# A change to a kernel

A Trainium2 kernel in raw Bass. Each change is traced through the code before it is run; then its result is given, and at the end why.

## The inputs

From the reference program:

~~~python
kernel_name = 'mk_gnn_ffn_d1_gnn_r8_162dd4'
~~~

The reference program's inputs, by name, type and shape:

~~~text
x: float32 [1250, 768]
src: int32 [21250]
dst: int32 [21250]
L0_gnn_W1: float32 [768, 2048]
L0_gnn_att_src1: float32 [4, 512]
L0_gnn_att_dst1: float32 [4, 512]
L0_gnn_b1: float32 [2048]
L0_gnn_W2: float32 [2048, 768]
L0_gnn_att_src2: float32 [1, 768]
L0_gnn_att_dst2: float32 [1, 768]
L0_gnn_b2: float32 [768]
L0_ffn_Wr: float32 [768, 8]
L0_ffn_w1: float32 [8, 768, 384]
L0_ffn_w3: float32 [8, 768, 384]
L0_ffn_w2: float32 [8, 384, 768]
L0_ffn_s1: float32 [768, 384]
L0_ffn_s3: float32 [768, 384]
L0_ffn_s2: float32 [384, 768]
~~~

## The kernel

This version passes the check below. Parts that the changes do not touch are left out, as marked.

~~~python
from contextlib import ExitStack
import numpy as np
import concourse.bass as bass
from concourse import mybir
ALU = mybir.AluOpType
ACT = mybir.ActivationFunctionType
AX = mybir.AxisListType
F32 = mybir.dt.float32
F16 = mybir.dt.float16
BF16 = mybir.dt.bfloat16
I32 = mybir.dt.int32
U32 = mybir.dt.uint32
SX = 64.0
SW = 1024.0
SA = 256.0
# ... lines 16 to 18 left out
def build(nc, x, src, dst, W1, as1, ad1, b1, W2, as2, ad2, b2, Wr, w1, w3, w2, s1, s3, s2, out):
    N, D = x.shape
    NE = src.shape[0]
    H, C = as1.shape
    E, _, INNER = w1.shape
    T = 125
    NT = N // T
    KD = D // 128
    CH = C // 128
    NCH = H * CH
# ... lines 29 to 54 left out
    selfs = [sorted({(c * DC) // T, (c * DC + DC - 1) // T}) for c in range(GC)]
    jobs = [[("e", t) for t in range(*window[c])] + [("s", t) for t in selfs[c]] for c in range(GC)]
# ... lines 57 to 62 stand in the diff
    def at(off, shape, dt):
        names[0] += 1
        return nc.alloc_sbuf_tensor_at(f"sb{names[0]}", list(shape), dt, offset=BASE + off)
    o_ct, o_p, o_h, o_e = 0, 25024, 75040, 116000
    CT = at(o_ct, [T, NT, N], F16)
# ... lines 68 to 73 stand in the diff
    EQ = at(o_h + 20480 + 4096, [85, 2, 2 * T], I32)
    EG = at(o_h + 20480 + 6144, [85, 2, 2 * T], F32)
# ... lines 76 to 84 left out
    XTR = at(o, [128, 3, 2, KD, T], F16); o += 9024
    W1S = at(o, [128, KD, 2, C], F16); o += 12288
    WST = at(o, [128, 2, D], F32); o += 6144
# ... lines 88 to 93 left out
    AR1 = at(o, [T, 2, C], F32); o += 4096
# ... lines 95 to 105 left out
    HT0 = at(o_e, [128, 2, NCH, T], F16)
# ... lines 107 to 112 left out
    X2 = at(o_w2s, [T, NT, D], F32)
    B2R = at(o_w2s + 30720, [T, D], F32)
    X2T = at(o_e, [128, 2, KD, N], F16)
# ... lines 116 to 125 left out
    BS = at(183040, [T, NT, 2, 6], F32)
# ... lines 127 to 150 left out
    LG = small([T, NT, E], F32)
# ... lines 152 to 171 left out
    SD = small([T, NT], F32)
# ... lines 173 to 195 left out
    WRS = mid([128, KD, 2, E], F16)
    WRG = mid([128, KD, E], F32)
    MV = mid([T, NT, 2], F32)
    assert o <= 207008, o
    BS1 = at(o_h + 20480 + 14336, [T, NT, 2, 6], F32)
    MV1 = at(o_h + 20480 + 15360, [T, NT, 2], F32)
    def dram(name, shape, dt):
        return nc.dram_tensor(name, list(shape), dt, kind="Internal").ap()
    XTD = dram("xt_d", [NT, 128, 2 * KD * T], F16)
# ... lines 205 to 207 left out
    H1D = dram("h1_d", [NT, 128, 2, NCH, T], F16)
# ... lines 209 to 211 left out
    with ctx:
        PS = ctx.enter_context(nc.psum_tensor("PS", [128, 8, 512], F32))
# ... lines 214 to 221 left out
                :, :, 0:5 * (T + 1)].rearrange("p a (i n) -> p a i n", n=T + 1)[:, :, :, 0:T]
        def sem(name):
# ... lines 224 to 230 stand in the diff
        s_dve = sem("dve_step")
        s_act = sem("act_step")
        s_keys = sem("keys_made")
        s_var = sem("variance_made")
        s_sd = sem("deviation_made")
        s_xn = sem("x_normalised")
# ... lines 237 to 240 left out
        s_wst = [sem(f"weights_in_slot{b}") for b in range(2)]
        s_wh = sem("weight_hi_made")
        s_wl = sem("weight_slot_used")
# ... lines 244 to 294 left out
        s_a2r = sem("al2_part_added")
        s_w2g = [sem(f"w2_in_slot{b}") for b in range(3)]
        s_w2h = sem("w2_hi")
        s_w2l = sem("w2_lo")
        s_ht = [sem(f"h1_loaded{b}") for b in range(2)]
        s_pj2 = sem("projection2_done")
        s_h2h = sem("h2_hi")
        s_h2l = sem("h2_lo")
        s_xb = sem("x_plus_bias")
        s_at2 = sem("attention2_done")
        s_x2 = sem("x2_made")
# ... lines 306 to 309 left out
        s_x2lo = sem("x2T_lo")
        s_wrl = sem("router_loaded")
        s_lg = sem("logits_done")
        s_lgm = sem("logits_shifted")
# ... lines 314 to 316 left out
        s_wgl = sem("ffn_weights_lo")
# ... lines 318 to 348 left out
        block = ctx.enter_context(nc.Block())
# ... lines 350 to 363 stand in the diff
        HALF = 2304
# ... lines 365 to 368 left out
        @block.sync
# ... lines 370 to 383 stand in the diff
                load_w1_rows(h, range(KD))
            def load_al(h):
                if h:
                    sp.wait_ge(s_hl, NT * h)
                sp.dma_start(AR1[:, 0, :], as1[h:h + 1, :].to_broadcast([T, C])).then_inc(s_arep, 16)
                sp.dma_start(AR1[:, 1, :], ad1[h:h + 1, :].to_broadcast([T, C])).then_inc(s_arep, 16)
            def load_w1_rows(h, ks):
                for k in ks:
                    load_w(w1_use(h, k), W1[128 * k:128 * k + 128, C * h:C * h + C])
# ... lines 393 to 397 left out
            def load_xt(h, i):
                v = NT + NT * h + i
                if v - 3 < NT:
                    sp.wait_ge(s_xts[v % 3], slot_uses(v - 3))
                else:
                    sp.wait_ge(s_proj, v - 3 - NT + 1)
                if h == 0:
                    sp.wait_ge(s_xts[i % 3], slot_uses(i))
                sp.dma_start(XTR[:, v % 3].rearrange("p a k n -> p (a k n)"), XTD[i]).then_inc(s_xts[v % 3], 16)
            def load_v2(ch):
                if ch >= 3:
# ... lines 409 to 421 stand in the diff
                load_xt(0, i)
                load_v2(3 + i)
            for ch in range(3 + NT, NCH):
# ... lines 425 to 444 left out
            def store_h1(h, c):
                g = CH * h + c
                sp.wait_ge(s_y6, 3 * (g + 1))
                for part in range(2):
                    sp.dma_start(H1D[:, :, part, g, :].rearrange("j p n -> p j n"),
                                 H1O[:, g % 2, part, :].rearrange("p (j n) -> p j n", n=T)
                                 ).then_inc(s_h1s[g % 2], 16)
            sp.wait_ge(s_vp, 2 * NCH)
            chain_row(0)
            load_w1(1)
            for i in range(3):
                load_xt(1, i)
# ... lines 457 to 464 stand in the diff
                    sp.wait_ge(s_w2l, ch - 2)
                u = NCH + ch
                sp.dma_start(W2G[u % 3][:, :], W2[128 * ch:128 * ch + 128, :]).then_inc(s_w2g[u % 3], 16)
            for h in range(H):
# ... lines 469 to 479 left out
                if h + 2 < H:
                    load_al(h + 2)
                    load_w1_rows(h + 2, range(2))
                if h + 1 == H:
                    sp.wait_ge(s_h1s[0], 32 * CH * (H - 1) // 2)
                    sp.wait_ge(s_h1s[1], 32 * CH * (H - 1) // 2)
                    sp.dma_start(HT0[:, :, 0:NCH - CH, :], H1D[0, :, :, 0:NCH - CH, :]).then_inc(s_a2v, 16)
                store_h1(h, 0)
                if h + 2 < H:
                    load_w1_rows(h + 2, range(2, 4))
# ... lines 490 to 495 left out
                if h + 2 < H:
                    load_w1_rows(h + 2, range(4, KD))
                    for i in range(3):
                        load_xt(h + 2, i)
# ... lines 500 to 503 left out
                if h + 1 == H:
                    for ch in range(11, NCH):
                        load_w2(ch)
                store_h1(h, 3)
                if h + 2 < H:
                    for i in range(3, NT):
                        load_xt(h + 2, i)
            def load_ht(j):
                if j == 0:
                    for b in range(2):
                        sp.wait_ge(s_h1s[b], 16 * NCH)
                    sp.dma_start(HT0[:, :, NCH - CH:NCH, :], H1D[0, :, :, NCH - CH:NCH, :]).then_inc(s_ht[0], 16)
                    return
                if j == 1:
                    sp.wait_ge(s_a2, NCH)
                if j >= 3:
                    sp.wait_ge(s_pj2, j - 1)
                sp.dma_start(HT[j % 2][:, :, :, :].rearrange("p a c n -> p (a c n)"),
# ... lines 522 to 532 stand in the diff
            load_masks(H, 4)
            chain_shift(H)
            for j in range(4, NT):
                load_ht(j)
            sp.wait_ge(s_pj2, NT)
            sp.dma_start(B2R[:, :], b2.rearrange("(o d) -> o d", o=1).to_broadcast([T, D])).then_inc(s_bias, 16)
            for j in range(NT):
                sp.dma_start(X2[:, j, :], x[T * j:T * j + T, :]).then_inc(x2_in[j][0], 16)
# ... lines 541 to 557 left out
            def load_ffn(n):
                for q in range(3):
                    sp.wait_ge(s_wgh, 3 * (n - 1) + q + 1)
                    sp.wait_ge(s_wgl, 3 * (n - 1) + q + 1)
# ... lines 562 to 571 left out
            for j in range(NT):
                sp.wait_ge(s_gl, j + 1)
                sp.dma_start(out[T * j:T * j + T, :], X2[:, j, :]).then_inc(s_fin, 16)
            sp.wait_ge(s_fin, 16 * NT)
        @block.gpsimd
        def _(pool):
            made = [0]
            def link(ins):
                made[0] += 1
                ins.then_inc(s_const, 1)
                pool.wait_ge(s_const, made[0])
# ... lines 583 to 600 left out
            def p_lo(h, i):
                q = NT * h + i
                pool.wait_ge(s_p5, q + 1)
                nc.gpsimd.tensor_tensor(P[:, i, 1, :], tmp(h, i)[0][:, :], P[:, i, 0, :], ALU.subtract
                                        ).then_inc(s_p6, 1)
            def h1_lo(h, c, b):
                g = CH * h + c
# ... lines 608 to 613 left out
                nc.gpsimd.tensor_tensor(H1O[:, g % 2, 1, lo:lo + n], YB[:, y % 3, 0:n],
                                        H1O[:, g % 2, 0, lo:lo + n], ALU.subtract).then_inc(s_y6, 1)
            pool.wait_ge(s_a2v, 32)
            for ch in range(NCH):
                pool.wait_ge(s_w2g[ch % 3], 16 * (ch // 3 + 1))
                for a in range(2):
                    k = 2 * ch + a
# ... lines 621 to 626 stand in the diff
                for c in range(CH):
                    if c == CH - 1 and h + 1 < H:
# ... lines 629 to 638 left out
            for j in range(NT):
                pool.wait_ge(*x2_in[j])
                nc.gpsimd.tensor_tensor(X2[:, j, :], X2[:, j, :], B2R[:, :], ALU.add).then_inc(s_xb, 1)
# ... lines 642 to 653 left out
            def act_lo(n, dst, src_, hi):
                pool.wait_ge(s_ah, n + 1)
                nc.gpsimd.tensor_tensor(dst, src_, hi, ALU.subtract).then_inc(s_alo, 1)
# ... lines 657 to 660 left out
            for j in range(NT):
                pool.wait_ge(s_sdc, j + 1)
                nc.gpsimd.tensor_tensor(X2[:, j, :], X2[:, j, :], YO[:, j % 2, :], ALU.add).then_inc(s_sdr, 1)
# ... lines 664 to 696 left out
            for q in range(GRN // 3):
                pool.wait_ge(s_wgl, 3 * E + q + 1)
# ... lines 699 to 712 left out
                    bounds_check=E * SLOTS - 1, oob_is_err=False,
                ).then_inc(last_in[j][0], 16)
# ... lines 715 to 730 stand in the diff
                    act.wait_ge(s_att, 5 * (h - 1))
                A(HB[h % 2][:, i, 0, :], PS[0:T, 6 + i % 2, :], ACT.Copy, scale=1.0 / SW).then_inc(s_hh, 1)
            def v2_sum(k):
                act.wait_ge(s_vp, k + 1)
                A(VP[k % 2][:, :], VP[k % 2][:, :], ACT.Copy, scale=SW, accum_out=V2F[:, k // 2, k % 2:k % 2 + 1]
                  ).then_inc(s_va, 1)
            for i in range(NT):
# ... lines 738 to 741 left out
                A(XTR[:, i % 3, 0].rearrange("p (a k) n -> p a (k n)", a=2), PS[:, b:b + 2, 0:375],
                  ACT.Copy).then_inc(s_xth, 1)
                if 4 <= i < 4 + KD:
                    w1_hi(0, (i - 4,))
            k = 0
            for i in range(NT):
                h_hi(0, i)
                while k * NT < 2 * NCH * (i + 1):
                    v2_sum(k)
                    k += 1
            w1_hi(1, range(KD))
            act.sem_inc(s_ce, 1)
            with act.Fori(0, NC // GC) as g:
                for c in range(GC):
                    act.wait_ge(s_cm, 1 + g * NJ + sum(len(j) for j in jobs[:c + 1]))
                    A(CT[:, :, bass.ds((GC * g + c) * DC, DC)],
                      PS[0:T, c, 0:KC].rearrange("p (i n) -> p i n", n=DC), ACT.Copy,
                      accum_out=CS[:, bass.ds(GC * g + c, 1)]).then_inc(s_ce, 1)
            def p_branch(h, i):
# ... lines 761 to 766 left out
                A(tmp(h, i)[0][:, :], ROW[:, 1, :], ACT.Identity, bias=ALF[:, h, i:i + 1]).then_inc(s_p1, 1)
            def p_exp(h, i):
                q = NT * h + i
                act.wait_ge(s_p2, q + 1)
                A(tmp(h, i)[0][:, :], tmp(h, i)[0][:, :], ACT.Exp).then_inc(s_p3, 1)
            def p_hi(h, i):
# ... lines 773 to 780 left out
                A(P[:, i, 0, :], tmp(h, i)[0][:, :], ACT.Copy).then_inc(s_p5, 1)
# ... lines 782 to 801 left out
            def y_hi(h, c, b):
# ... lines 803 to 809 left out
                A(H1O[:, g % 2, 0, lo:lo + n], YB[:, y % 3, 0:n], ACT.Copy).then_inc(s_y5, 1)
            def w2_hi(ch):
# ... lines 812 to 815 left out
                A(W2S[ch][:, 0, :], W2G[u % 3][:, :], ACT.Copy, scale=SW).then_inc(s_w2h, 1)
            for j in range(NT):
# ... lines 818 to 821 left out
                A(MSK[:, j % 2, :].rearrange("p (a i n) -> p a i n", a=2, n=T), blocks16(PH, T, 2 * (j % 3)),
                  ACT.Relu, bias=1.0, scale=-1.0).then_inc(s_act, 1)
                act.wait_ge(s_act, j + 1)
                A(MSK[:, j % 2, :], MSK[:, j % 2, :], ACT.Copy, scale=NEG).then_inc(s_mm, 1)
# ... lines 826 to 831 left out
            for h in range(H):
                for c in range(CH):
# ... lines 834 to 846 left out
                if h + 1 < H:
                    for i in range(NPRE, NT + NPRE):
                        if h + 2 < H:
                            h_hi(h + 2, i - NPRE)
                        if i < NT + 2:
                            p_step(h + 1, i)
            def h2_hi(j):
                act.wait_ge(s_pj2, j + 1)
                b = 2 * (j % 2)
                A(H2[j][:, 0, 0:D].rearrange("p (a n) -> p a n", a=2), PS[0:T, b:b + 2, 0:DH], ACT.Copy,
                  scale=1.0 / SW).then_inc(s_h2h, 1)
            act.wait_ge(s_w2l, NCH)
            for i in range(NT + 2):
# ... lines 860 to 862 left out
            def x2t_hi(i):
                act.wait_ge(s_x2t, i + 1)
                b = 2 * (i % 2)
                A(X2T[:, 0, :, T * i:T * i + T].rearrange("p (a k) n -> p a k n", a=2),
                  PS[:, b:b + 2, 0:375].rearrange("p a (k n) -> p a k n", n=T), ACT.Copy).then_inc(s_x2h, 1)
# ... lines 868 to 874 stand in the diff
            def ffn_hi(n, q):
# ... lines 876 to 883 left out
                A(WS[n % 2][:, 0, HALF * q:HALF * q + HALF], (WG0 if n == 0 and q < 2 else WG)[:, HALF * q:HALF * q + HALF], ACT.Copy,
                  scale=SW).then_inc(s_wgh, 1)
# ... lines 886 to 889 left out
            act.wait_ge(s_lgm, 1)
            A(LG[:, :, :], LG[:, :, :], ACT.Exp).then_inc(s_pe, 1)
            def silu(n, w):
# ... lines 893 to 895 left out
                A(SG[:, n % 2, 0:w], PS[:, 6, 0:w], ACT.Silu, scale=1.0 / (SX * SW)).then_inc(s_sg, 1)
            def act_hi(n, dst_, w):
                act.wait_ge(s_gx, n + 1)
                A(dst_, SG[:, n % 2, 0:w], ACT.Copy).then_inc(s_ah, 1)
# ... lines 900 to 905 left out
            for j in range(NT):
# ... lines 907 to 909 left out
                A(YO[:, j % 2, :].rearrange("p (a n) -> p a n", a=2), PS[0:T, 6:8, 0:DH], ACT.Copy,
                  scale=1.0 / (SA * SW)).then_inc(s_sdc, 1)
            def xg_hi(g):
# ... lines 913 to 917 left out
                A(XGT[e % 2][:, 0, :, SC * c:SC * c + SC].rearrange("p (a k) n -> p a k n", a=2),
                  PS[:, b:b + 2, 0:3 * SC].rearrange("p a (k n) -> p a k n", n=SC), ACT.Copy).then_inc(s_xgh, 1)
            def y_out(g):
# ... lines 921 to 927 left out
                A(YO[0:SC, g % 2, :].rearrange("p (a n) -> p a n", a=2), PS[0:SC, b:b + 2, 0:DH], ACT.Copy,
                  scale=1.0 / (SA * SW)).then_inc(s_yo, 1)
# ... lines 930 to 948 left out
        def _(dve):
            V = nc.vector
            made = [0]
            def link(ins):
                made[0] += 1
                ins.then_inc(s_dve, 1)
                dve.wait_ge(s_dve, made[0])
# ... lines 956 to 964 left out
            dve.wait_ge(s_const, 15)
# ... lines 966 to 971 left out
            def norm(X, BSt, MVt, tiles, turn):
                for i in tiles:
                    for a in range(2):
                        V.bn_stats(BSt[:, i, a, :], X[:, i, DH * a:DH * a + DH]).then_inc(s_dve, 1)
                        made[0] += 1
                dve.wait_ge(s_dve, made[0])
                for i in tiles:
                    V.bn_aggr(MVt[:, i, :], BSt[:, i, :, :].rearrange("p a s -> p (a s)")).then_inc(s_dve, 1)
                    made[0] += 1
                dve.wait_ge(s_dve, made[0])
                a, b = tiles[0], tiles[-1] + 1
                V.tensor_scalar(MVt[:, a:b, 1], MVt[:, a:b, 1], EPS, None, ALU.add).then_inc(s_var, 1)
# ... lines 984 to 1000 stand in the diff
                if i == 0:
                    dve.wait_ge(s_arep, 32 * (h + 1))
                dve.wait_ge(s_hh, q + 1)
                for a in range(2):
                    V.tensor_tensor_reduce(HB[h % 2][:, i, 1, :], PS[0:T, 6 + i % 2, :], AR1[:, a, :],
                                           1.0 / (SX * SW), 0.0, ALU.mult, ALU.add, AL[:, a, h, i:i + 1]
# ... lines 1007 to 1009 left out
                V.scalar_tensor_tensor(HB[h % 2][:, i, 1, :], PS[0:T, 6 + i % 2, :], 1.0 / SW,
                                       HB[h % 2][:, i, 0, :], ALU.mult, ALU.subtract).then_inc(s_hl, 1)
            for i in range(NT):
                dve.wait_ge(s_xth, i + 1)
                b = 6 - 2 * (i % 2)
                V.tensor_tensor(XTR[:, i % 3, 1].rearrange("p (a k) n -> p a (k n)", a=2), PS[:, b:b + 2, 0:375],
                                XTR[:, i % 3, 0].rearrange("p (a k) n -> p a (k n)", a=2), ALU.subtract
                                ).then_inc(s_xtl, 1)
                if 4 <= i < 4 + KD:
                    w1_lo(0, (i - 4,))
# ... lines 1020 to 1026 left out
            def chain_row(h):
                dve.wait_ge(s_alt, h + 1)
                if h:
# ... lines 1030 to 1036 stand in the diff
                    for kind, t in jobs[c]:
                        col = (t + GT * g) if kind == "e" else (KT + t + 2 * g)
                        if n == 0:
                            dve.wait_ge(s_cm, g * NJ + 1)
                        elif n >= RO and n % RG == 0:
# ... lines 1042 to 1069 left out
            dve.wait_ge(s_va, 2 * NCH)
# ... lines 1071 to 1089 left out
            def chain_shift(h):
# ... lines 1091 to 1095 left out
                V.scalar_tensor_tensor(AA[:, 1, :], aD, SLOPE, MM[:, :], ALU.mult, ALU.subtract).then_inc(s_aa, 1)
# ... lines 1097 to 1140 left out
            def y_elu(h, c, b):
                y = 3 * (CH * h + c) + b
# ... lines 1143 to 1146 left out
            def a2_add(g):
                dve.wait_ge(s_a2, g + 1)
                if g:
                    dve.wait_ge(s_a2r, g)
                V.tensor_tensor(A2C[:, :], A2C[:, :], PS[0:T, 7, 0:2 * NT], ALU.add).then_inc(s_a2r, 1)
            def w2_lo(ch):
                dve.wait_ge(s_w2h, ch + 1)
                V.scalar_tensor_tensor(W2S[ch][:, 1, :], W2G[(NCH + ch) % 3][:, :], SW, W2S[ch][:, 0, :], ALU.mult,
                                       ALU.subtract).then_inc(s_w2l, 1)
            for h in range(H):
# ... lines 1157 to 1159 left out
                if h:
                    a2_add(CH * h - 1)
                dve.wait_ge(s_rd, 3 * (h + 1))
                for c in range(CH):
# ... lines 1164 to 1175 stand in the diff
                    if c == 0 and h + 1 < H:
                        for j in range(NT):
# ... lines 1178 to 1188 left out
            a2_add(NCH - 1)
            dve.wait_ge(s_a2r, NCH)
            link(V.tensor_scalar(AL[:, 0, H, :], A2C[:, 0:2 * NT:2], 1.0 / (SX * SW), None, ALU.mult))
            V.tensor_scalar(AL[:, 1, H, :], A2C[:, 1:2 * NT:2], 1.0 / (SX * SW), None, ALU.mult).then_inc(s_a2r, 1)
            dve.wait_ge(s_a2r, NCH + 1)
            chain_row(H)
            for j in range(NT):
                chain_max(H, j)
            chain_shift(H)
            chain_shift_rows(H)
            def h2_lo(j):
                dve.wait_ge(s_h2h, j + 1)
                b = 2 * (j % 2)
                V.memset(H2[j][:, 0, D:D + 1], 1.0).then_inc(s_h2l, 1)
                V.memset(H2[j][:, 1, D:D + 1], 0.0).then_inc(s_h2l, 1)
                V.scalar_tensor_tensor(H2[j][:, 1, 0:D].rearrange("p (a n) -> p a n", a=2),
                                       PS[0:T, b:b + 2, 0:DH], 1.0 / SW,
                                       H2[j][:, 0, 0:D].rearrange("p (a n) -> p a n", a=2), ALU.mult,
                                       ALU.subtract).then_inc(s_h2l, 1)
# ... lines 1208 to 1211 left out
            def x2t_lo(i):
                dve.wait_ge(s_x2h, i + 1)
                b = 2 * (i % 2)
                V.tensor_tensor(X2T[:, 1, :, T * i:T * i + T].rearrange("p (a k) n -> p a k n", a=2),
                                PS[:, b:b + 2, 0:375].rearrange("p a (k n) -> p a k n", n=T),
                                X2T[:, 0, :, T * i:T * i + T].rearrange("p (a k) n -> p a k n", a=2),
                                ALU.subtract).then_inc(s_x2lo, 1)
            dve.wait_ge(s_wh, KD * H + 1)
            V.scalar_tensor_tensor(WRS[:, :, 1, :], WRG[:, :, :], SW, WRS[:, :, 0, :], ALU.mult, ALU.subtract
                                   ).then_inc(s_wl, 1)
            for j in range(NT):
# ... lines 1223 to 1227 left out
                link(V.scalar_tensor_tensor(X2[:, j, 0:DH + 1], PS[0:T, b, 0:DH + 1], ZZ[:, j:j + 1],
                                            X2[:, j, 0:DH + 1], ALU.mult, ALU.add))
# ... lines 1230 to 1236 stand in the diff
                V.tensor_scalar(XN2[:, j % 2, :], X2[:, j, :], MV[:, j, 0:1], SD[:, j:j + 1], ALU.subtract,
                                ALU.mult).then_inc(s_xn2, 1)
                if j:
                    x2t_lo(j - 1)
            def ffn_lo(n, q):
                dve.wait_ge(s_wgh, 3 * n + q + 1)
                V.scalar_tensor_tensor(WS[n % 2][:, 1, HALF * q:HALF * q + HALF],
                                       (WG0 if n == 0 and q < 2 else WG)[:, HALF * q:HALF * q + HALF], SW,
                                       WS[n % 2][:, 0, HALF * q:HALF * q + HALF], ALU.mult, ALU.subtract
                                       ).then_inc(s_wgl, 1)
            ffn_lo(0, 0)
            x2t_lo(NT - 1)
# ... lines 1249 to 1256 stand in the diff
                            ALU.subtract).then_inc(s_lgm, 1)
            def gate_up(n, w):
                dve.wait_ge(s_sg, n + 1)
                dve.wait_ge(s_udn, n + 1)
                V.scalar_tensor_tensor(SG[:, n % 2, 0:w], PS[:, 7, 0:w], SA / (SX * SW),
                                       SG[:, n % 2, 0:w], ALU.mult, ALU.mult).then_inc(s_gx, 1)
            dve.wait_ge(s_pe, 1)
            link(V.tensor_reduce(RK[:, 0, :], LG[:, :, :], AX.X, ALU.add))
            link(V.reciprocal(RK[:, 1, :], RK[:, 0, :]))
            link(V.tensor_tensor(LG[:, :, :], LG[:, :, :], RK[:, 1, :].unsqueeze(2).to_broadcast([T, NT, E]),
                                 ALU.mult))
            for j in range(NT):
                link(V.max(M8[:, j, :], LG[:, j, :]))
                link(V.max_index(I8[:, j, :], M8[:, j, :], LG[:, j, :]))
# ... lines 1271 to 1358 left out
            def xg_lo(g):
# ... lines 1360 to 1362 left out
                V.tensor_tensor(XGT[e % 2][:, 1, :, SC * c:SC * c + SC].rearrange("p (a k) n -> p a k n", a=2),
                                PS[:, b:b + 2, 0:3 * SC].rearrange("p a (k n) -> p a k n", n=SC),
                                XGT[e % 2][:, 0, :, SC * c:SC * c + SC].rearrange("p (a k) n -> p a k n", a=2),
                                ALU.subtract).then_inc(s_xgl, 1)
# ... lines 1367 to 1397 left out
            for j in range(NT):
                dve.wait_ge(*last_in[j])
                V.scalar_tensor_tensor(X2[:, j, :], GRL[0:T, j, :], WL[:, j:j + 1], X2[:, j, :], ALU.mult, ALU.add
                                       ).then_inc(s_gl, 1)
        @block.tensor
        def _(pe):
            M = nc.tensor.matmul
            def mm3(out_, lhs, rhs, first, last):
                for a, b in ((0, 0), (0, 1), (1, 0)):
                    ins = M(out_, lhs(a), rhs(b), start=first and a + b == 0, stop=last and a == 1)
                return ins
            pe.wait_ge(s_const, 15)
# ... lines 1410 to 1413 left out
                                              EK[:, a, T * q:T * q + T], idf[0:85, 0:85])
# ... lines 1415 to 1422 stand in the diff
                for k in range(KD):
                    ins = nc.tensor.transpose(PS[:, b + k // 3, T * (k % 3):T * (k % 3) + T],
# ... lines 1425 to 1431 stand in the diff
                    if i == 0 and h == 0:
# ... lines 1433 to 1437 left out
                    if i < 2 and h:
                        pe.wait_ge(s_alc, h)
                        if h >= 2:
                            pe.wait_ge(s_a2r, CH * (h - 1) - 1)
                    for k in range(KD):
                        ins = mm3(PS[0:T, 6 + i % 2, :], lambda a: XTR[:, v % 3, a, k, :],
                                  lambda b: W1S[:, k, b, :], k == 0, k == KD - 1)
                    ins.then_inc(s_proj, 1)
            def chain_row(h):
                if h < H:
                    pe.wait_ge(s_hl, NT * (h + 1))
                else:
                    pe.wait_ge(s_a2r, NCH + 1)
# ... lines 1451 to 1499 left out
            def att(h, c):
                a_ = 5 * h + c + 1
                t = 3 * (a_ % 2)
                if a_ >= 2:
# ... lines 1504 to 1507 left out
                    else:
                        pe.wait_ge(s_y1, 3 * (CH * h0 + c0))
                else:
                    pe.wait_ge(s_mm, NT)
                for i in range(NT):
                    if c < 0:
                        pe.wait_ge(s_p6, NT * h + i + 1)
                        for b, (lo, n) in enumerate(BLK):
                            for part in range(2):
                                ins = M(PS[:, t + b, 0:n], ones[:, :], P[:, i, part, lo:lo + n],
# ... lines 1518 to 1523 stand in the diff
                            for b, (lo, n) in enumerate(BLK):
# ... lines 1525 to 1527 left out
                        if c == CH - 1 and i < NT - 1:
                            ins.then_inc(s_pf, 1)
                ins.then_inc(s_att, 1)
            def al2(g):
                pe.wait_ge(s_y6, 3 * (g + 1))
                if g:
                    pe.wait_ge(s_a2r, g)
                if g % CH == CH - 1 or g == 0:
                    pe.wait_ge(s_hl, NT * min(H, g // CH + (3 if g else 2)))
                for j in range(NT):
                    ins = mm3(PS[0:T, 7, 2 * j:2 * j + 2], lambda a: H1O[:, g % 2, a, T * j:T * j + T],
                              lambda b: V2S[:, g, b, :], True, True)
                ins.then_inc(s_a2, 1)
            for h in range(H):
                att(h, -1)
                if h + 1 < H:
                    chain_row(h + 1)
                if h:
# ... lines 1546 to 1553 stand in the diff
            for j in range(NT):
                ht = HT[j % 2]
                if j == 0:
                    ht = HT0
                    pe.wait_ge(s_a2v, 48)
                    pe.wait_ge(s_y1, 3 * NCH)
                elif j == 1:
                    pe.wait_ge(s_ht[1], 16)
                else:
                    pe.wait_ge(s_ht[j % 2], 16 * (j // 2 + 1))
                    pe.wait_ge(s_h2l, 3 * (j - 1))
                b = 2 * (j % 2)
                for ch in range(NCH):
                    if j == 0:
                        pe.wait_ge(s_w2l, ch + 1)
                        if ch == NCH - CH:
                            al2(NCH - 1)
                            chain_row(H)
                            pe.wait_ge(s_ht[0], 16)
                    for q in range(2):
# ... lines 1574 to 1580 stand in the diff
                if i >= 2:
                    pe.wait_ge(s_x2lo, i - 1)
                b = 2 * (i % 2)
                for k in range(KD):
                    ins = nc.tensor.transpose(PS[:, b + k // 3, T * (k % 3):T * (k % 3) + T],
                                              XN2[:, i % 2, 128 * k:128 * k + 128], idf[0:T, 0:T])
                ins.then_inc(s_x2t, 1)
            pe.wait_ge(s_aac, H + 1)
            for j in range(NT):
                if j >= 2:
                    pe.wait_ge(s_x2, j - 1)
                b = 4 + 2 * (j % 2)
                for i in range(NT):
                    if j == 0:
                        pe.wait_ge(s_p6, NT * H + i + 1)
                        pe.wait_ge(s_h2l, 3 * (i + 1))
                    for q, (lo, n) in enumerate(((0, DH + 1), (DH + 1, DH))):
                        ins = mm3(PS[0:T, b + q, 0:n], lambda a: P[:, i, a, T * j:T * j + T],
                                  lambda r: H2[i][:, r, lo:lo + n], i == 0, i == NT - 1)
# ... lines 1600 to 1612 stand in the diff
                    pe.wait_ge((s_sg, s_gx)[q], n)
                for k in range(KD):
                    ins = mm3(PS[:, 6 + q, 0:w],
                              lambda a: wb[:, a, HALF * q + INNER * k + 128 * m:HALF * q + INNER * k + 128 * m + 128],
                              lambda r: rhs(r, k), k == 0, k == KD - 1)
# ... lines 1618 to 1630 left out
            def down(lhs, wb, o_):
                for q in range(2):
                    for m in range(KI):
                        ins = mm3(o_(q), lambda a: lhs(a, m),
# ... lines 1635 to 1647 stand in the diff
                            rank_rows(3 * (n - RANK_FROM) + r)
                if n == 2:
                    pe.wait_ge(s_s3, 1)
                    for v, S_ in enumerate((S3, O3[0], O3[1])):
                        for j in range(NT):
# ... lines 1653 to 1658 stand in the diff
                if j:
                    pe.wait_ge(s_sdc, j)
# ... lines 1661 to 1673 left out
            def rows_T(g):
# ... lines 1675 to 1680 left out
                for k in range(KD):
# ... lines 1682 to 1686 left out
            for e in range(E):
                wb = WS[(e + 1) % 2]
                pe.wait_ge(s_xgl, 4 * (e + 1))
                pe.wait_ge(s_wgl, 3 * (e + 2) - 1)
# ... lines 1691 to 1697 left out
                for c in range(4):
# ... lines 1699 to 1702 left out
                    if c == 0:
                        pe.wait_ge(s_alo, 9 + KI * (e + 1))
                        pe.wait_ge(s_gx, 9 + KI * (e + 1))
                        pe.wait_ge(s_wgl, 3 * (e + 2))
# ... lines 1707 to 1732 left out
~~~

## The check

Each version is built for the chip and then run in the instruction-level simulator with its race detector on. The run must end, and the outputs must be finite and agree with the reference within bounds. A version can fail by a data race, a semaphore race, a deadlock, NaN or inf, wrong values, a read of memory that it has not written, or a refusal by the build. The simulator fills memory that was never written with NaN and refuses most reads of bytes that still belong to an earlier tile. The race detector takes semaphore waits and drains, with what follows from them, as order. Queue order serves between TensorE's matmuls and transposes, except in the row-tile case below; on another engine it does not order a compute instruction's write after an earlier compute instruction's read, whatever the distance. It also counts as data races, when nothing orders them, two engines on one PSUM bank and 32-partition quadrant, reads included; two matmuls from different row tiles of one tiling mode into one bank and quadrant; and two Pool instructions in which different Q7 cores both read or both write the same 16 partitions, the cores being counted from each operand's start partition. A wait on an engine's compute instruction covers its earlier compute instructions. Most reads of SBUF or PSUM bytes last written under another tensor's name are refused, padding included.

## Change 1, to the kernel above

~~~diff
--- before.py
+++ after.py
@@ -57,6 +57,7 @@
     NJ = sum(len(j) for j in jobs)
     KA = KT + NT
     TOTAL = NE + N
+    PIECES = [(0, 2), (2, 5), (5, NT)]
     OLP = -(-KA // NT)
     BASE = 16512
     names = [0]
@@ -68,6 +69,7 @@
     P = at(o_p, [T, NT, 2, N], F16)
     OL = at(o_p, [T, KA, T], F16)
     XA = at(o_p, [T, NT, D], F32)
+    W1F = at(o_p + 30720, [128, KD, C], F32)
     HB = [at(o_h + b * 20480, [T, NT, 2, C], F16) for b in range(2)]
     ED = at(o_h + 20480, [85, 2, 2, T], I32)
     EF = at(o_h + 20480 + 2048, [85, 2, 2 * T], F32)
@@ -224,7 +226,7 @@
             return ctx.enter_context(nc.semaphore(name))
         s_const = sem("consts_made")
         s_edges = sem("edges_loaded")
-        s_x = [sem(f"x_loaded{b}") for b in range(2)]
+        s_x = [sem(f"x_loaded{b}") for b in range(3)]
         s_bias = sem("biases_loaded")
         s_once = sem("keys_then_total_on_tensor_engine")
         s_a2v = sem("a2_loaded")
@@ -350,14 +352,19 @@
         last_in = [(s_xg[j], 16 * (E * 4 // XGN + 1)) for j in range(XGN)]
         last_in += [(s_ggl[j], 16) for j in range(NT - XGN)]
         def w1_use(h, k):
-            return KD * h + k
+            return KD * (h - 1) + k
+        def w1_in(h, k):
+            if h == 0:
+                return W1F[:, k, :], s_wst[0], 16
+            u = w1_use(h, k)
+            return WST[:, u % 2, 0:C], s_wst[u % 2], 16 * (u // 2 + 1 + (1 - u % 2))
         def tmp(h, i):
             q = NT * h + i
             if h < H:
                 return TMP[q % 4], q - 3
             return TMP[i % 3], max(q - 2, NT * H)
         x2_in = [(s_xts[b], 16 * (len(range(b, NT + NT * H, 3)) + 1)) for b in range(3)]
-        x2_in += [(s_wst[b], 16 * (KD * H // 2 + 1)) for b in range(2)]
+        x2_in += [(s_wst[b], 16 * (KD * (H - 1) // 2 + 2 - b)) for b in range(2)]
         x2_in += [(s_w2g[b], 16 * (len(range(b, 2 * NCH, 3)) + 1)) for b in range(3)]
         x2_in += [(s_h1s[b], 16 * (NCH + 1)) for b in range(2)]
         NPRE = 4
@@ -370,14 +377,14 @@
         def _(sp):
             sp.dma_start(ED[:, 0], src.rearrange("(a q p) -> q a p", a=2, p=T)).then_inc(s_edges, 16)
             sp.dma_start(ED[:, 1], dst.rearrange("(a q p) -> q a p", a=2, p=T)).then_inc(s_edges, 16)
-            for b in range(2):
-                sp.dma_start(XA[:, 5 * b:5 * b + 5, :],
-                             x[5 * T * b:5 * T * b + 5 * T, :].rearrange("(i p) d -> p i d", p=T)).then_inc(s_x[b], 16)
+            for n, (a, b) in enumerate(PIECES):
+                sp.dma_start(XA[:, a:b, :], x[T * a:T * b, :].rearrange("(i p) d -> p i d", p=T)
+                             ).then_inc(s_x[n], 16)
+            sp.dma_start(W1F[:, :, :], W1[:, 0:C].rearrange("(k p) c -> p k c", p=128)).then_inc(s_wst[0], 16)
             with nc.allow_non_contiguous_dma(reason="one small column load"):
                 sp.dma_start(b1c[:, :], b1.rearrange("(c p) -> p c", p=128)).then_inc(s_bias, 16)
             def load_w(u, view):
-                if u >= 2:
-                    sp.wait_ge(s_wl, u - 1)
+                sp.wait_ge(s_wl, KD + max(u - 1, 0))
                 sp.dma_start(WST[:, u % 2, 0:view.shape[1]], view).then_inc(s_wst[u % 2], 16)
             def load_w1(h):
                 load_al(h)
@@ -409,13 +416,10 @@
                     sp.wait_ge(s_vp, 2 * (ch - 2))
                 sp.dma_start(WV[ch % 3][:, :], W2[128 * ch:128 * ch + 128, :]).then_inc(s_w2g[ch % 3], 16)
             load_al(0)
-            load_w1_rows(0, range(2))
             sp.dma_start(A2R[:, 0, :], as2.to_broadcast([128, D])).then_inc(s_a2v, 16)
             sp.dma_start(A2R[:, 1, :], ad2.to_broadcast([128, D])).then_inc(s_a2v, 16)
             for i in range(NT):
                 store_xt(i)
-                if 4 <= i < 4 + KD - 2:
-                    load_w1_rows(0, (i - 2,))
             for ch in range(3):
                 load_v2(ch)
             for i in range(NT):
@@ -457,8 +461,10 @@
             for j in range(NT):
                 sp.wait_ge(s_mm, j + 1)
                 sp.dma_start(MSKD[j], MSK[:, j % 2, :]).then_inc(s_ms[j % 2], 16)
+            for i in range(3, 6):
+                load_xt(1, i)
             chain_shift(0)
-            for i in range(3, NT):
+            for i in range(6, NT):
                 load_xt(1, i)
             def load_w2(ch):
                 if ch >= 3:
@@ -522,11 +528,11 @@
                              H1D[j].rearrange("p a c n -> p (a c n)")).then_inc(s_ht[j % 2], 16)
             load_ht(0)
             load_ht(1)
+            load_ht(2)
             sp.wait_ge(s_w2l, NCH)
             for t in range(4):
                 load_masks(H, t)
             sp.wait_ge(s_pj2, 1)
-            load_ht(2)
             chain_row(H)
             load_ht(3)
             sp.wait_ge(s_mu, NT * H + 2)
@@ -621,6 +627,11 @@
                     if k >= 2:
                         pool.wait_ge(s_va, k - 1)
                     nc.gpsimd.tensor_tensor(VP[a][:, :], WV[ch % 3][:, :], A2R[:, a, :], ALU.mult).then_inc(s_vp, 1)
+            for k in range(KD):
+                w = w1_in(1, k)[0]
+                pool.wait_ge(s_wh, KD + k + 1)
+                link(nc.gpsimd.tensor_scalar(w, w, SW, None, ALU.mult))
+                nc.gpsimd.tensor_tensor(W1S[:, k, 1, :], w, W1S[:, k, 0, :], ALU.subtract).then_inc(s_wl, 1)
             for i in range(NT):
                 p_lo(0, i)
             for h in range(H):
@@ -715,16 +726,16 @@
         @block.scalar
         def _(act):
             A = nc.scalar.activation
-            for b in range(2):
-                act.wait_ge(s_var, b + 1)
-                A(SD[:, 5 * b:5 * b + 5], MV1[:, 5 * b:5 * b + 5, 1], ACT.Sqrt).then_inc(s_sd, 1)
+            for n, (a, b) in enumerate(PIECES):
+                act.wait_ge(s_var, n + 1)
+                A(SD[:, a:b], MV1[:, a:b, 1], ACT.Sqrt).then_inc(s_sd, 1)
             def w1_hi(h, ks):
                 for k in ks:
                     if h and k == 0:
                         act.wait_ge(s_proj, NT * h)
-                    u = w1_use(h, k)
-                    act.wait_ge(s_wst[u % 2], 16 * (u // 2 + 1))
-                    A(W1S[:, k, 0, :], WST[:, u % 2, 0:C], ACT.Copy, scale=SW).then_inc(s_wh, 1)
+                    w, arrived, value = w1_in(h, k)
+                    act.wait_ge(arrived, value)
+                    A(W1S[:, k, 0, :], w, ACT.Copy, scale=SW).then_inc(s_wh, 1)
             def h_hi(h, i):
                 act.wait_ge(s_proj, NT * h + i + 1)
                 if h >= 2 and i == 0:
@@ -868,7 +879,7 @@
             act.wait_ge(s_wrl, 16)
             A(WRS[:, :, 0, :], WRG[:, :, :], ACT.Copy, scale=SW).then_inc(s_wh, 1)
             for j in range(NT):
-                act.wait_ge(s_var, 3 + j)
+                act.wait_ge(s_var, len(PIECES) + 1 + j)
                 A(SD[:, j:j + 1], MV[:, j, 1:2], ACT.Sqrt).then_inc(s_sd, 1)
                 if j:
                     x2t_hi(j - 1)
@@ -984,17 +995,16 @@
                 dve.wait_ge(s_sd, turn)
                 link(V.reciprocal(SD[:, a:b], SD[:, a:b]))
                 link(V.tensor_scalar(SD[:, a:b], SD[:, a:b], SX, None, ALU.mult))
-            for b in range(2):
-                dve.wait_ge(s_x[b], 16)
-                norm(XA, BS1, MV1, range(5 * b, 5 * b + 5), b + 1)
-                for i in range(5 * b, 5 * b + 5):
+            for n, (a, b) in enumerate(PIECES):
+                dve.wait_ge(s_x[n], 16)
+                norm(XA, BS1, MV1, range(a, b), n + 1)
+                for i in range(a, b):
                     V.tensor_scalar(XA[:, i, :], XA[:, i, :], MV1[:, i, 0:1], SD[:, i:i + 1], ALU.subtract,
                                     ALU.mult).then_inc(s_xn, 1)
             def w1_lo(h, ks):
                 for k in ks:
-                    u = w1_use(h, k)
                     dve.wait_ge(s_wh, KD * h + k + 1)
-                    V.scalar_tensor_tensor(W1S[:, k, 1, :], WST[:, u % 2, 0:C], SW, W1S[:, k, 0, :], ALU.mult,
+                    V.scalar_tensor_tensor(W1S[:, k, 1, :], w1_in(h, k)[0], SW, W1S[:, k, 0, :], ALU.mult,
                                            ALU.subtract).then_inc(s_wl, 1)
             def h_lo(h, i):
                 q = NT * h + i
@@ -1030,7 +1040,6 @@
                     dve.wait_ge(s_aad, 16 * h)
                 V.tensor_copy(TR[0:NT, :], PS[0:NT, 6, 0:T]).then_inc(s_alc, 1)
             chain_row(0)
-            w1_lo(1, range(KD))
             with dve.Fori(0, NC // GC) as g:
                 n = 0
                 for c in range(GC):
@@ -1164,12 +1173,14 @@
                     if c == CH - 1 and h + 1 < H:
                         for i in range(NPRE):
                             p_step(h + 1, i)
+                    if c == CH - 1:
+                        a2_add(CH * h + c - 1)
                     att_read(h, c)
                     for b in range(3):
                         y_elu(h, c, b)
                     if c == 1 and h + 1 < H:
                         chain_shift_rows(h + 1)
-                    if c:
+                    if 0 < c < CH - 1:
                         a2_add(CH * h + c - 1)
                     if c < 3 and h + 2 < H:
                         w1_lo(h + 2, range(2 * c, 2 * c + 2))
@@ -1230,7 +1241,7 @@
                 V.scalar_tensor_tensor(X2[:, j, DH + 1:D], PS[0:T, b + 1, 0:DH - 1], ZZ[:, j:j + 1],
                                        X2[:, j, DH + 1:D], ALU.mult, ALU.add).then_inc(s_x2, 1)
                 dve.wait_ge(s_x2, j + 1)
-                norm(X2, BS, MV, (j,), 3 + j)
+                norm(X2, BS, MV, (j,), len(PIECES) + 1 + j)
                 if j >= 2:
                     dve.wait_ge(s_x2t, j - 1)
                     dve.wait_ge(s_xns[j % 2], 16 * (j // 2))
@@ -1249,8 +1260,8 @@
             ffn_lo(0, 1)
             ffn_lo(0, 2)
             dve.wait_ge(s_lg, 1)
-            dve.wait_ge(s_const, 22)
-            link(V.tensor_scalar(LG[:, :, :], PS[0:T, 7, 0:NT * E].rearrange("p (j e) -> p j e", e=E),
+            dve.wait_ge(s_const, 22 + KD)
+            link(V.tensor_scalar(LG[:, :, :], PS[0:T, 5, 0:NT * E].rearrange("p (j e) -> p j e", e=E),
                                  1.0 / (SX * SW), None, ALU.mult))
             link(V.tensor_reduce(RK[:, 0, :], LG[:, :, :], AX.X, ALU.max))
             V.tensor_tensor(LG[:, :, :], LG[:, :, :], RK[:, 0, :].unsqueeze(2).to_broadcast([T, NT, E]),
@@ -1415,8 +1426,6 @@
             ins.then_inc(s_once, 1)
             for i in range(NT):
                 pe.wait_ge(s_xn, i + 1)
-                if i == 0:
-                    pe.wait_ge(s_xn, NT)
                 if i >= 2:
                     pe.wait_ge(s_xtl, i - 1)
                 b = 6 - 2 * (i % 2)
@@ -1425,7 +1434,7 @@
                                               XA[:, i, 128 * k:128 * k + 128], idf[0:T, 0:T])
                 ins.then_inc(s_xT, 1)
             def proj(h, tiles=range(NT)):
-                pe.wait_ge(s_wl, w1_use(h, KD - 1) + 1)
+                pe.wait_ge(s_wl, KD * (h + 1))
                 for i in tiles:
                     v = NT + NT * h + i
                     pe.wait_ge(s_xts[v % 3], 16 * (v // 3 + 1))
@@ -1518,6 +1527,8 @@
                                         start=i == 0 and part == 0, stop=i == NT - 1 and part == 1)
                     else:
                         hb = HB[h % 2]
+                        if c and i == 7:
+                            al2(CH * h + c - 1)
                         if c == 2 and i == 5 and h + 1 < H:
                             chain_shift(h + 1)
                         for pa, pb in ((0, 0), (0, 1), (1, 0)):
@@ -1546,8 +1557,6 @@
                     al2(CH * h - 1)
                 for c in range(CH):
                     att(h, c)
-                    if c:
-                        al2(CH * h + c - 1)
                 if h + 2 < H:
                     pe.wait_ge(s_aac, h + 2)
                     proj(h + 2)
@@ -1574,7 +1583,7 @@
                         ins = mm3(PS[0:T, b + q, 0:DH], lambda a: ht[:, a, ch, :],
                                   lambda r: W2S[ch][:, r, DH * q:DH * q + DH], ch == 0, ch == NCH - 1)
                 ins.then_inc(s_pj2, 1)
-                if j == 1:
+                if j == 3:
                     chain_shift(H)
             def x2_T(i):
                 pe.wait_ge(s_xn2, i + 1)
@@ -1600,13 +1609,20 @@
                 ins.then_inc(s_at2, 1)
                 if j:
                     x2_T(j - 1)
+            def logits(j):
+                for k in range(KD):
+                    ins = mm3(PS[0:T, 5, E * j:E * j + E], lambda a: X2T[:, a, k, T * j:T * j + T],
+                              lambda r: WRS[:, k, r, :], k == 0, k == KD - 1)
+                return ins
+            pe.wait_ge(s_wl, KD * H + 1)
+            pe.wait_ge(s_x2, NT - 1)
+            pe.wait_ge(s_x2lo, NT - 2)
+            for j in range(NT - 2):
+                logits(j)
             x2_T(NT - 1)
             pe.wait_ge(s_x2lo, NT)
-            pe.wait_ge(s_wl, KD * H + 1)
-            for j in range(NT):
-                for k in range(KD):
-                    ins = mm3(PS[0:T, 7, E * j:E * j + E], lambda a: X2T[:, a, k, T * j:T * j + T],
-                              lambda r: WRS[:, k, r, :], k == 0, k == KD - 1)
+            for j in range(NT - 2, NT):
+                ins = logits(j)
             ins.then_inc(s_lg, 1)
             def gate_or_up(n, q, wb, rhs, w, m):
                 if n:
@@ -1635,13 +1651,11 @@
                                   lambda r: wb[:, r, 2 * HALF + D * m + DH * q:2 * HALF + D * m + DH * q + DH],
                                   m == 0, m == KI - 1)
                 return ins
-            pe.wait_ge(s_wgl, 3)
+            pe.wait_ge(s_wgl, 2)
             for n in range(9):
                 m, b = divmod(n, 3)
                 lo, w = BLK[b]
                 for q in range(2):
-                    if n == 0 and q == 1:
-                        pe.wait_ge(s_lgm, 1)
                     gate_or_up(n, q, WS[0], lambda r, k: X2T[:, r, k, lo:lo + w], w, m)
                     if n >= RANK_FROM:
                         for r in ((0,), (1, 2))[q]:
@@ -1653,6 +1667,7 @@
                             ins = nc.tensor.transpose(PB[0:24, col16(2 * v, j):col16(2 * v, j) + T], S_[:, j, :],
                                                       idb[0:T, 0:T])
                         ins.then_inc(s_s3t, 1)
+            pe.wait_ge(s_wgl, 3)
             pe.wait_ge(s_alo, 9)
             pe.wait_ge(s_gx, 9)
             for j in range(NT):
~~~

### Trace

1. Hunks, in order.
- `PIECES`; `W1F` at `o_p + 30720`; a third `s_x`.
- `w1_use` drops head 0; `w1_in` gives tile, semaphore and value; `x2_in` counts for `s_wst` change.
- SP: x in three pieces, W1F on `s_wst[0]`, new wait in `load_w`, head-0 row loads removed, `load_xt(1, 3..5)` before `chain_shift(0)`, `load_ht(2)` before `s_w2l` and `s_pj2`.
- Pool: low half of W1 for head 1, through WST and `s_const`.
- ACT and DVE: norm pieces, `w1_in`, `s_var` turns, `w1_lo(1)` removed, `a2_add` moved, `s_const` 22 becomes 22+KD, logits read from bank 5.
- PE: `s_xn` NT wait removed, `proj` wait rewritten, `al2` inside `att` at i=7, `chain_shift(H)` at j=3, logits split and in bank 5, `s_lgm` wait removed, `s_wgl` 3 split into 2 and 3.

2. Sizes. The old halves 5+5 give NT=10; T=125, N=1250. `a (k n)` with 375 columns gives KD=6, D=768, DH=384. X2 to B2R is 30720 bytes, which agrees. `PS[0:T, 6 + i % 2, :]` holds C=512, so CH=4. P is 10·2·1250·2 = 50000 bytes. W1F ends at 30720 + 12288 = 43008 within it, after XA's 30720. Does OL overlap W1F? With src as 2·85·125 edges, KA is 188, so OL is 47000 bytes and overlaps. The lines that write OL are left out. Any write after `h_lo(0,0)` is ordered: that waits `s_hh`, behind `s_proj`, behind `pe.wait_ge(s_wl, KD * (h + 1))` = 6, which covers all reads of W1F by ACT and DVE. That much closes.

3. `s_wst`. W1F takes slot 0 to 16. u=0 expects 16·(0+1+1)=32, u=1 expects 16 on slot 1, u=2 expects 48. `load_w` waits `s_wl` 6, 6, 7, and s_wl=7 means use 0 is consumed. Since s_wl≥6 implies ACT passed `s_wst[0]`≥16, no two DMAs are in flight on one of these semaphores. For `x2_in`, slot 0 has 1+3(H-1) loads before, then one more: 3(H-1)+2, as written; slot 1 gives 3(H-1)+1. These counts close.

4. Pool's W1 loop. `pool.wait_ge(s_wh, KD + k + 1)` follows ACT's read of the same WST slot, so the in-place scale is safe; `link` waits before the subtract reads it. W1S is free because `w1_hi(1,0)` waits `s_proj` 10. `s_wl` goes 7 to 12 from Pool, and DVE's increments for head 2 follow `s_proj` 20, itself behind `s_wl` 12. All operands are SBUF, so Pool may use them. Six links move DVE's later constant from 22 to 28, as written.

5. Norm. `s_var` and `s_sd` count 1, 2, 3, then 4+j on both sides. PE may now transpose XA tile 0 while DVE normalises later tiles: `s_xn` i+1 covers each tile, and banks 6,7 and 4,5 alternate under `s_xtl` i-1. The byte ranges of different i are disjoint. No fault.

6. `load_xt(1,3)`: v=23 waits `s_proj` 11; v=25 waits 13, tile 2 of projection 1. Could that depend on SP's `chain_shift(0)`? Tile 2 needs tile 0 drained from bank 6; the order of those calls on ACT and DVE is left out. Nothing printed shows a cycle.

7. `al2` at i=7 of `att(h,c)`, for g=4h+c-1, uses bank 7 beside att's banks 0 to 5. It needs `s_y6` of the previous chunk, and DVE runs `y_elu(c-1)` before `att_read(c)`. For c=3, `a2_add` precedes `att_read` and waits `s_a2` from inside the same att. No cycle. `proj(h+2)` needs `s_a2r` 4(h+1)-1, covered by that call.

8. Logits in bank 5. Attention tile 8 used banks 4,5; `pe.wait_ge(s_x2, NT - 1)` = 9 covers DVE's reads of it. Tile 9 uses 6,7. DVE reads bank 5 after `s_lg`. Gate n=0 overwrites bank 6 after `x2_T(9)`, behind `s_xn2` 10, after x2 of tile 9 was read. Bank 7 no longer holds logits, so removing `s_lgm` is sound. `s_wgl` 2 covers the gate and up parts, and 3 precedes the down projection.

9. `load_ht(2)`. Its increment is `s_ht[j % 2]`, so `s_ht[0]`, as for `load_ht(0)`. SP now runs `load_ht(0)`, `load_ht(1)`, `load_ht(2)` with one wait between: `if j == 1: sp.wait_ge(s_a2, NCH)`. For j=2 the guard `if j >= 3` adds nothing. Is the first DMA known complete before the third starts? The only shown waiter on its 16 is PE's `pe.wait_ge(s_ht[0], 16)`, which stands after `al2(NCH - 1)` and `chain_row(H)` at ch = NCH-CH. `s_a2` reaches NCH through that very `al2`, before the wait.

So the order can be: PE finishes `al2(NCH-1)`; SP issues loads 1 and 2; only later does PE wait for `s_ht[0]` ≥ 16. `al2` waits `s_y6`, `s_a2r` and perhaps `s_hl`, none of which carries the HT0 load. Could the first load of HT0 help? It uses `s_a2v`, another semaphore.

Both DMAs may therefore be in flight with 16 increments each on one semaphore, and a count of 16 may be, for example, 9 of one and 7 of the other. The Trainium skill's page on DMA bandwidth and descriptors gives this case: two DMAs in flight sharing a semaphore let the wait pass before the first has landed, and one issuing queue gives no completion order. Before the change `sp.wait_ge(s_pj2, 1)` stood in front, after PE's wait. The suspicion stands.

10. `chain_shift(H)` at j=3. PE at j=2 waits `s_h2l` 3 and at j=3 waits 6, hence `h2_lo(0)` and `h2_lo(1)`. On DVE, `h2_lo` is defined and called after `chain_shift_rows(H)`. If that call waits for PE's `chain_shift(H)`, as its place in the head loop suggests, PE waits for DVE and DVE for PE. The old j==1 was just before that bound. The bodies are left out, so the cycle is likely but not shown. It would come later than step 9: tile 0 is still in progress there, tiles 2 and 3 here.

11. Ranking. Step 9 rests on printed lines alone, holds on every schedule as a missing order, and arises in the first projection tile. Step 10 is a later and partly hidden hang. HT0 read too early is a consequence of the same unsafe wait. The forecast is a semaphore race on `s_ht[0]`, with the deadlock as second candidate.

Verdict before the run: it fails with a semaphore race (chance of passing: 7 in 100).

### Result

The version failed with a semaphore race.

~~~text
SemaphoreRace: PE (I-9556) waits for semaphore $183 h1_loaded0 >= 16, which can be met by SP (I-553) (incremented it to 16) and also by SP (I-556) (incremented it to 32): on hardware the wait may pass after either.
~~~

## Trying a fix

Step 9: PE's wait for h1_loaded0 >= 16 can be met by I-553, `load_ht(0)`, or I-556, `load_ht(2)`. SP must see 16 before issuing the latter. Step 10's likely deadlock is mended too: `h2_lo(0)` follows `chain_shift_rows(H)`, so PE needs `chain_shift(H)` before tile 2.

~~~diff
--- before.py
+++ after.py
@@ -529,4 +529,5 @@
             load_ht(0)
             load_ht(1)
+            sp.wait_ge(s_ht[0], 16)
             load_ht(2)
             sp.wait_ge(s_w2l, NCH)
@@ -1584,5 +1585,5 @@
                                   lambda r: W2S[ch][:, r, DH * q:DH * q + DH], ch == 0, ch == NCH - 1)
                 ins.then_inc(s_pj2, 1)
-                if j == 3:
+                if j == 1:
                     chain_shift(H)
             def x2_T(i):
~~~

With SP's wait, the third load's increments come after the 16 that PE counts, so the race closes; later counts stay as they are. The wait needs only a load already issued. `chain_shift(H)` returns to its proven place. The remaining risks are that the storage of `HT[0]`, whose line is left out, is still in use this early, and that the early `load_xt(1, 3..5)` hides a cycle. A pass is somewhat more likely than not. Chance of passing: 66 in 100.

The patched version passed the check.

The run confirms that the patched lines pass the check; the patched version was not run on a chip. SP's wait cures the race, and gives up the overlap of tile 0's last load with tile 2's, with SP's later loads behind it. `if j == 1:` takes back a part of the change. No run tested it alone, so "so PE needs `chain_shift(H)` before tile 2" is a guess at left-out bodies. A separate semaphore for tile 0's load would keep the overlap.

## Why change 1 failed

An increment that a wait did not count is safe if it is ordered after the wait, or after the increments that the wait counted. The message applies that rule. Before the change, `sp.wait_ge(s_pj2, 1)` stood ahead of `load_ht(2)`, and it passed only after PE's own wait. A chip would be exposed as well: PE could multiply the last four chunks of `HT0` before they arrive, giving wrong values without an error. Not run there.

The trace in hindsight. The forecast was right, by the real cause. Step 9 decided it, and its counts hold.

Step 10's possible cycle rested on left-out bodies, and the first run stopped without settling it. The patched version does not keep that placement: it issues `chain_shift(H)` after tile 1, ahead of PE's first wait on `s_h2l`. Its pass fits the suspicion but does not prove it, since the placement at j=3 was never run with the race cured.

Steps 2 and 6 also leaned on unseen lines (the writes to OL, the order around `chain_shift(0)`). The patched version keeps those edits and passes, so the check found no fault in them.

To carry over. When a DMA load is issued earlier, list the loads that share its semaphore and check that the later load is ordered after the consumer's wait for the earlier count, or after the increments that this wait counts; a wait on the consumer's progress that the load has been moved ahead of may have been that order.
